# A change to a kernel

A Trainium2 kernel in raw Bass. Each change is traced through the code before it is run; then its result is given, and at the end why.

## The inputs

The reference program's inputs, by name, type and shape:

~~~text
L0_attn_x: float32 [1, 2048, 512]
L0_attn_ln1_g: float32 [512]
L0_attn_ln1_b: float32 [512]
L0_attn_ln2_g: float32 [512]
L0_attn_ln2_b: float32 [512]
L0_attn_tm_g: float32 [512]
L0_attn_tm_b: float32 [512]
L0_attn_time_decay: float32 [512]
L0_attn_time_first: float32 [512]
L0_attn_Wk: float32 [512, 512]
L0_attn_Wv: float32 [512, 512]
L0_attn_Wr: float32 [512, 512]
L0_attn_Wo: float32 [512, 512]
L0_attn_bo: float32 [512]
L0_attn_cm_g: float32 [512]
L0_attn_cm_b: float32 [512]
L0_attn_Wck: float32 [512, 2048]
L0_attn_Wcv: float32 [2048, 512]
L0_attn_Wcr: float32 [512, 512]
L0_ffn_gate_w: float32 [512, 32]
L0_ffn_e_bias: float32 [32]
L0_ffn_Wu: float32 [32, 512, 256]
L0_ffn_Wd: float32 [32, 256, 512]
L0_ffn_Wsu: float32 [512, 1024]
L0_ffn_Wsd: float32 [1024, 512]
~~~

## The kernel

This version passes the check below. Parts that the changes do not touch are left out, as marked.

~~~python
import concourse.bass as bass
from concourse import mybir
from contextlib import ExitStack
F = mybir.dt.float32
R = mybir.dt.float32r
HALF = mybir.dt.float16
I32 = mybir.dt.int32
U32 = mybir.dt.uint32
ALU = mybir.AluOpType
ACT = mybir.ActivationFunctionType
AX = mybir.AxisListType.X
P = 128
T, H = 2048, 512
NT = T // P
BT = 4
NB = NT // BT
BLK = BT * P
# ... lines 18 to 20 left out
SI = 1024
NSI = SI // P
# ... lines 23 to 25 left out
SLOT_TILES = T * TOPK // P + E
GROUP = 12
GROUP_MUL, GROUP_SHIFT = (1 << 17) // GROUP + 1, 17
PACK = 6
OWNER_BITS = 5
assert E == 1 << OWNER_BITS and SLOT_TILES % GROUP == 0 and GROUP % 4 == 0
assert all(n * GROUP_MUL >> GROUP_SHIFT == n // GROUP and n * GROUP_MUL < 1 << 24 for n in range(SLOT_TILES))
KB = 1024
SBUF0 = 16512
class Steps:
    def __init__(self, engine, sem, base=0):
        self.engine, self.sem, self.base, self.k = engine, sem, base, 0
    def do(self, instruction):
        self.k += 1
        instruction.then_inc(self.sem, 1)
        return self.k
    def sync(self, apart=False):
        (wait_apart if apart else type(self.engine).wait_ge)(self.engine, self.sem, self.base + self.k)
def wait_apart(engine, sem, value):
    engine.wait_ge(sem, value)
    engine.nop(nofuse=True)
def program(nc, a, out, scratch):
    ctx = ExitStack()
    sem_names = {}
    def sem(name):
        if name not in sem_names:
            sem_names[name] = ctx.enter_context(nc.semaphore(name))
        return sem_names[name]
    def at(name, shape, dt, kb):
        return nc.alloc_sbuf_tensor_at(name, shape, dt, offset=SBUF0 + int(kb * KB))
    with ctx:
        z_d = scratch("z_d", [T, H])
# ... lines 58 to 64 stand in the diff
        open_rows = shx_d[T - BLK:T].rearrange("(n p) (u d) -> p n u d", p=P, u=2)
        ident = at("ident", [P, P], F, 200.5)
        onesq = at("onesq", [P, P], F, 201)
        sbc = at("sbc", [P, H], F, 201.5)
        tf = at("tf", [P, C], F, 203.5)
        ages = at("ages", [P, NT], F, 203.5625)
        mean0 = at("mean0", [P, NT], F, 203.625)
        rstd0 = at("rstd0", [P, NT], F, 203.6875)
        zrow = at("zrow", [P, H], HALF, 203.75)
        nsc = at("nsc", [P, 16, BT], F, 204.75)
        nsci = at("nsci", [P, 2, BT], I32, 205)
        bns = at("bns", [P, BT, 6], F, 205.0625)
        bna = at("bna", [P, BT, 2], F, 205.1875)
        tri = at("tri", [P, P], HALF, 205.25)
        ones16 = at("ones16", [P, P], HALF, 205.5)
        wck = [[at(f"wck_{s}{q}", [P, C, BLK], R, 32 * n + 8 * q) for q in range(4)] for n, s in enumerate(("hi", "lo"))]
        wcr = [at(f"wcr_{s}", [P, C, H], R, 64 + 8 * n) for n, s in enumerate(("hi", "lo"))]
        g1b = at("g1b", [P, 2, H], F, 196.5)
        tdb = at("tdb", [P, H], F, 182)
        bob = at("bob", [P, H], F, 205.75)
        wo = at("wo", [P, C, H], F, 8)
        dec = at("dec", [P, 8, H], F, 16)
        pv = at("pv", [P, C, H], F, 16)
        tmp0 = at("tmp0", [P, BT, H], F, 24)
        xq = at("xq", [P, 8, H], F, 48)
        wv = at("wv", [P, C, H], F, 120)
        ages_row = at("ages_row", [P, T], F, 128)
        unused = at("unused", [P, T], F, 172.5)
        xs = at("xs", [P, C, BLK + 1], F, 186)
        mix = [[at(f"mix_{s}{n}", [P, C, BLK], R, kb) for s, kb in zip(("hi", "lo"), kbs)]
               for n, kbs in enumerate(((136, 144), (128, 172.5)))]
        wr = [at(f"wr_{s}", [P, C, H], R, kb) for s, kb in (("hi", 152.5), ("lo", 164.5))]
        wcv = [[at(f"wcv_{s}{n}", [P, C, H], R, kb) for s, kb in zip(("hi", "lo"), kbs)]
               for n, kbs in enumerate(((80, 88), (128, 172.5)))]
        mx = [at(f"mx{n}", [P, C, BLK], F, kb) for n, kb in enumerate((144, 172.5))]
        raws = {name: at(f"raw_{name}", [P, C, H], F, kb) for name, kb in (
# ... lines 101 to 103 left out
        zo = [at(f"zo{n}", [P, H], F, kb) for n, kb in enumerate((162.5, 194.5))]
        chain_f = at("chain_f", [P, 3, 12], F, 184)
        chain_i = at("chain_i", [P, 2, 12], I32, 184.25)
        tm_g, tm_b, decay, tf_g, om_g, tf_b, dsum, dwb, vm = (at(name, [P, C], F, 184.5 + n / 32) for n, name in enumerate(
# ... lines 108 to 110 left out
        bns0, bns1 = (at(name, [P, 4, 6], F, 185 + n / 4) for n, name in enumerate(("bns0", "bns1")))
        bna0, bna1 = (at(name, [P, 4, 2], F, 185.125 + n / 4) for n, name in enumerate(("bna0", "bna1")))
# ... lines 113 to 117 left out
        xcT = [at(f"xcT_{s}", [P, C, BLK + 1], R, 136 + 8.0625 * n) for n, s in enumerate(("hi", "lo"))]
        rc = at("rc", [P, BT, H], F, 152.5)
        ra = at("ra", [P, 2, BLK], F, 160.5)
        ksp = [at(f"ksp_{s}", [P, 2, BLK], R, 164.5 + 4 * n) for n, s in enumerate(("hi", "lo"))]
        hT = [at(f"hT_{c}", [P, 2, BLK], R, kb) for c, kb in enumerate((172.5, 176.5, 196, 186))]
# ... lines 123 to 128 left out
        wsu = [at(f"wsu_{s}", [P, C, SI], R, 16 * n) for n, s in enumerate(("hi", "lo"))]
        hT3 = at("hT3", [P, 2, C, BLK], R, 96)
        wsd = [at(f"wsd_{s}", [P, NSI, H], R, 32 + 16 * n) for n, s in enumerate(("hi", "lo"))]
# ... lines 132 to 134 left out
        big = [at(f"big{n}", [P, NT, E], F, kb) for n, kb in enumerate((186, 188, 190, 192, 196, 198))]
# ... lines 136 to 140 left out
        iota_q = at("iota_q", [P, SLOT_TILES], F, 181)
        token = at("token", [P, NT], F, 181.375)
        four = at("four", [P, NT], F, 181.4375)
        before = at("before", [P, GROUPS, GROUPS], F, 181.5)
        top8 = at("top8", [P, NT, 8], F, 181.5625)
        ebias = at("ebias", [P, E], F, 200)
        small = at("small", [P, 8, NT * GROUPS], F, 182.1875)
        smi = at("smi", [P, 2, NT * GROUPS], I32, 184.1875)
        slot_i = at("slot_i", [P, TOPK, NT], I32, 184.6875)
        share = at("share", [P, NT, E], F, 158.5)
        ends_i = at("ends_i", [P, E], I32, 185.1875)
        owner_i = at("owner_i", [P, SLOT_TILES], I32, 185.3125)
        passes_i = at("passes_i", [P, 2], I32, 185.6875)
        rows_i = at("rows_i", [P, SLOT_TILES + GROUP], I32, 94.875)
        spare = at("spare", [P, SLOT_TILES], F, 207)
        hot_f = at("hot_f", [P, NT, SLOT_TILES], HALF, 194)
        WSLOTS = 8
        w8 = at("w8", [P, WSLOTS, C * EI + EI // P * H], F, 96)
        wu8, wd8 = w8[:, :, 0:C * EI], w8[:, :, C * EI:]
        XRING, YRING = 12, 6
        xg = [at(f"xg{n}", [P, H + E], F, 201 if n == XRING - 1 else 2.125 * (n % 6) + (185.75 if n < 6 else 80))
              for n in range(XRING)]
        xT4 = at("xT4", [P, 2, C * P], F, 180.5)
        a4 = at("a4", [P, 2, EI], F, 203.125)
        wus = [at(f"wus{n}", [P, C * EI], F, kb) for n, kb in enumerate((90.625, 160.5))]
        aT4 = at("aT4", [P, 2, 2, EI], R, 164.5)
        yo = [at(f"yo{n}", [P, H], F, kb) for n, kb in enumerate((172.5, 174.5, 176.5, 178.5, 198.5, 205.125))]
        wd_hi = [at(f"wd_hi{n}", [P, EI // P * H], R, kb) for n, kb in enumerate((72, 64, 168.5))]
        wd_lo = [at(f"wd_lo{n}", [P, EI // P * H], R, kb) for n, kb in enumerate((68, 76))]
# ... lines 170 to 177 stand in the diff
        def rsqrt_of(dve, st, v, y, half, magic, t):
            st.do(nc.vector.tensor_scalar(half, v.bitcast(I32), 1, None, ALU.logical_shift_right))
            st.sync()
            st.do(nc.vector.tensor_scalar(magic, half, -1.0, float(0x5F3759DF), ALU.mult, ALU.add))
            guess = magic.bitcast(F)
            for _ in range(3):
                st.sync()
                st.do(nc.vector.scalar_tensor_tensor(out=t, in0=guess, scalar=-0.5, in1=guess, op0=ALU.mult, op1=ALU.mult))
                st.sync()
                st.do(nc.vector.tensor_tensor(t, t, v, ALU.mult))
                st.sync()
                st.do(nc.vector.scalar_tensor_tensor(out=y, in0=t, scalar=1.5, in1=guess, op0=ALU.add, op1=ALU.mult))
                guess = y
            st.sync()
        def rsqrt(dve, st, v, y):
            rsqrt_of(dve, st, v, y, nsci[:, 0], nsci[:, 1], nsc[:, 15])
        STATS_STEPS = 2 * BT + 1
        def stats(dve, st, src, eps):
            for j in range(BT):
                st.do(nc.vector.bn_stats(bns[:, j], src[:, j]))
            st.sync(apart=True)
            for j in range(BT):
                st.do(nc.vector.bn_aggr(bna[:, j], bns[:, j]))
            st.sync()
            st.do(nc.vector.tensor_scalar(nsc[:, 1], bna[:, :, 1], eps, None, ALU.add))
            st.sync()
        SETS = ((0, 1), (2, 3, 4, 5), (6, 7, 8, 9), (10, 11, 12, 13), (14, 15))
        f1_flat = f1[:].rearrange("p a j d -> p (a j) d")
# ... lines 206 to 222 left out
        def dve_lo(dve, name):
            hi, lo = SPLITS[name]
            dve.wait_ge(sem("whi"), split_count(name))
            nc.vector.tensor_tensor(flat(lo), flat(raws[name]), flat(hi), ALU.subtract).then_inc(sem("wlo"), 1)
        def dve_params(dve, st):
# ... lines 228 to 231 left out
            st.do(nc.vector.tensor_tensor(om_g[:], tm_g[:], tf_g[:], ALU.subtract))
            st.do(nc.vector.tensor_copy(xs[:, :, 0:1], tf_b[:].unsqueeze(2)))
# ... lines 234 to 238 left out
        def dve_set(dve, st, g, middle=None):
# ... lines 240 to 243 left out
            for k, tile in enumerate(prev):
                st.do(nc.vector.bn_stats(bns1[:, k], xt(tile)))
            for k, tile in enumerate(cur):
                if tile == 1:
                    dve.wait_ge(sem("x1_in"), 16)
                elif tile % 2 == 0:
                    dve.wait_ge(sem(f"part_in{tile // 2}"), 16)
# ... lines 251 to 272 left out
            if cur:
# ... lines 274 to 276 left out
                for k, tile in enumerate(cur):
                    st.do(nc.vector.scalar_tensor_tensor(out=xt(tile), in0=xt(tile), scalar=bna0[:, k, 0:1],
                                                         in1=g1b[:, 0], op0=ALU.subtract, op1=ALU.mult))
# ... lines 280 to 282 left out
                for k, tile in enumerate(cur):
# ... lines 284 to 297 left out
        def pool_mix_lo(pool, b):
            hi, lo = mix[b % 2]
            for c in range(C):
                pool.wait_ge(sem("mixhi_in"), b * C + c + 1)
                nc.gpsimd.tensor_tensor(lo[:, c], mx[b % 2][:, c], hi[:, c], ALU.subtract).then_inc(sem("mixlo_in"), 1)
# ... lines 303 to 367 left out
        def stage1_scalar(act):
            for n, v in enumerate(("ln1_g", "ln1_b")):
# ... lines 370 to 428 left out
        def stage1_gpsimd(pool):
            nc.gpsimd.iota(ages[:], [[-P, NT]], base=T - 1, channel_multiplier=-1,
                           allow_small_or_imprecise_dtypes=True).then_inc(sem("ages_in"), 1)
            nc.gpsimd.iota(ages_row[:], [[1, T]], base=0, channel_multiplier=0,
# ... lines 433 to 435 left out
            nc.gpsimd.memset(zrow[:], 0.0).then_inc(sem("cst"), 1)
# ... lines 437 to 475 left out
        def pe_beta(pe):
            pe.wait_ge(sem("wv_in"), 16)
            pe.wait_ge(sem("pt_in"), 16 * 4)
            for h in range(C):
                for c in range(C):
                    i = nc.tensor.matmul(bank[7][:, h * P:(h + 1) * P], wv[:, c, h * P:(h + 1) * P],
                                         tm_b[:, c:c + 1].to_broadcast([P, P]),
# ... lines 483 to 526 left out
        def split_product(dst, lhs, rhs, n):
            parts = [(0, 0), (0, 1), (1, 0)]
            for c in range(n):
                for k, (l, r) in enumerate(parts):
# ... lines 531 to 541 left out
        def sp_raw(sp, name, rows):
            sp.dma_start(raws[name][:], rows).then_inc(sem(raw_loaded(name)[0]), 16)
        def sp_x(sp, n):
            sp.dma_start((f1_flat if n < 4 else xq[:])[:, 2 * (n % 4):2 * (n % 4) + 2], x_pairs[n]).then_inc(sem(f"part_in{n}"), 16)
# ... lines 546 to 558 left out
        def stage1_sync(sp):
# ... lines 560 to 563 left out
            for name, credit in (("u_in", 4), ("h_st", 16), ("kc_free", 2), ("klo_in", 2), ("vc_done", 2),
# ... lines 565 to 582 left out
            for n, v in enumerate(("ln2_g", "ln2_b", "cm_g", "cm_b")):
# ... lines 584 to 605 left out
        def xx(b, j):
            return f1[:, bass.ds(b & 1, 1), j].rearrange("p a d -> p (a d)")
        def dve_front_x(dve, b, x0=tmp):
            st = Steps(dve, sem("front_dve"), b * FRONT - (0 if isinstance(b, int) and b == 0 else BT))
            wait_apart(dve, sem("x2_in"), 32 if isinstance(b, int) else 16 * b + 16)
            if not isinstance(b, int):
                wait_apart(dve, sem("ht_st"), 16 * C * (b - 1) + 16)
                wait_apart(dve, sem("lg_in"), b - 1)
            for j in range(BT):
                st.do(nc.vector.tensor_scalar(x0[:, j], xx(b, j), mean0[:, bass.ds(b * BT + j, 1)],
                                              rstd0[:, bass.ds(b * BT + j, 1)], ALU.subtract, ALU.mult))
            return st
        def dve_front(dve, b, st=None, x0=tmp, before=()):
            if st is None:
                st = dve_front_x(dve, b)
            opening = isinstance(b, int) and b == 0
# ... lines 622 to 635 left out
            for n in (0, 2):
# ... lines 637 to 641 left out
                for j in range(BT):
                    st.do(nc.vector.scalar_tensor_tensor(out=to[:, j], in0=src[:, j], scalar=bna[:, j, 0:1],
                                                         in1=g2b[:, n], op0=ALU.subtract, op1=ALU.mult))
# ... lines 645 to 653 left out
        def dve_lo_xc(dve, b, first=False):
            for c in range(C):
                dve.wait_ge(sem("hiT_in"), b * C + c + 1)
                nc.vector.tensor_tensor(xcT[1][:, c, 1:BLK + 1], bank[TURNED[-1][c] if first else 6 + c % 2][:], xcT[0][:, c, 1:BLK + 1],
                                        ALU.subtract).then_inc(sem("loT_in"), 1)
# ... lines 659 to 663 left out
        def dve_tail_b(dve, b):
# ... lines 665 to 669 left out
            stats(dve, st, f1[:, bass.ds(b & 1, 1)].rearrange("p a j d -> p (a j) d"), EPS_OUT)
            rsqrt(dve, st, nsc[:, 1], nsc[:, 2])
            for j in range(BT):
                nc.vector.tensor_scalar(hb[:, j], xx(b, j), bna[:, j, 0:1], nsc[:, 2, j:j + 1],
                                        ALU.subtract, ALU.mult).then_inc(sem("h_in"), 1)
            dve.wait_ge(sem("h_in"), b * BT + BT)
            assert st.k == TAIL, (st.k, TAIL)
        def dve_lo_h(dve, b):
            for c in range(C):
                dve.wait_ge(sem("hiTH_in"), b * C + c + 1)
                nc.vector.tensor_tensor(hT[c][:, 1], bank[6 + c % 2][:], hT[c][:, 0],
                                        ALU.subtract).then_inc(sem("loTH_in"), 1)
        def stage2_vector(dve, front):
# ... lines 683 to 692 left out
            nc.vector.tensor_tensor(gw[:, :, 1], gwf[:], gw[:, :, 0], ALU.subtract).then_inc(sem("gwlo"), 1)
# ... lines 694 to 737 left out
        def act_inner_up(act, n, i, kc):
            act.wait_ge(sem("kc_in"), n + 1)
            act.wait_ge(sem("klo_in"), n + 1)
            nc.scalar.activation(ra[:, i % 2], bank[kc + i % 2][:], ACT.Relu).then_inc(sem("kc_free"), 1)
            act.wait_ge(sem("kc_free"), n + 3)
            nc.scalar.activation(ra[:, i % 2], ra[:, i % 2], ACT.Square).then_inc(sem("sq"), 1)
        def act_inner_hi(act, n, i):
            act.wait_ge(sem("sq"), n + 1)
            act.wait_ge(sem("vc_done"), n + 1)
            nc.scalar.activation(ksp[0][:, i % 2], ra[:, i % 2], ACT.Copy).then_inc(sem("khi_in"), 1)
# ... lines 748 to 758 left out
        def act_router_behind(act, b, i):
# ... lines 760 to 762 left out
            if i == TH_AT + 2:
                wait_apart(act, sem("tsc_in"), b + 1)
                nc.scalar.activation(scores[:, bass.ds(b * BT, BT)].rearrange("p j e -> p (j e)"), bank[6][:, 0:BT * E],
                                     ACT.Sigmoid).then_inc(sem("sc_in"), 1)
        EARLY = {0: "wcv2", 1: "wck1", 2: "wck2", 3: "wck3", 5: "wcv3"}
        def act_block2(act, b, first=False, last=False):
# ... lines 769 to 779 left out
        def stage2_scalar(act):
# ... lines 781 to 784 left out
            act_block2(act, NB - 1, last=True)
        def pool_inner(pool, n, i):
            pool.wait_ge(sem("khi_in"), n + 1)
            nc.gpsimd.tensor_tensor(ksp[1][:, i % 2], ra[:, i % 2], ksp[0][:, i % 2],
                                    ALU.subtract).then_inc(sem("klo_in"), 1)
        def stage2_gpsimd(pool):
            with pool.Fori(0, NB) as b:
                for i in range(NCI):
                    pool_inner(pool, b * NCI + i, i)
# ... lines 794 to 797 left out
        def pe_inner_down(pe, n, i, last, rhs, to=0, rows=range(BT)):
            pe.wait_ge(sem("klo_in"), n + 3)
            for j in rows:
                for k, (l, r) in enumerate(((0, 0), (0, 1), (1, 0))):
                    m = nc.tensor.matmul(bank[to + j][:], ksp[l][:, i % 2, j * P:(j + 1) * P], rhs(r),
                                         start=i == 0 and k == 0, stop=i == last and k == 2)
                if to and i == last:
                    m.then_inc(sem("sum3"), 1)
            if not (to and i == last) and rows[-1] == BT - 1:
# ... lines 807 to 849 left out
        def pe_turn_xc(pe, b, c):
            opening = isinstance(b, int) and b == 0
            rows = tmp0 if opening else f2
# ... lines 853 to 859 left out
            for j in range(BT):
                m = nc.tensor.transpose(to[:, j * P:(j + 1) * P], rows[:, j, c * P:(c + 1) * P], ident[:])
            m.then_inc(sem("trT_in"), 1)
        def pe_block2(pe, b, first=False, last=False):
# ... lines 864 to 871 left out
            def down(i, rows=range(BT)):
# ... lines 873 to 875 left out
                pe_inner_down(pe, b * NCI + i, i, NCI - 1, lambda s: vring[:, i % 4, s * H:(s + 1) * H], rows=rows)
# ... lines 877 to 882 left out
            for i in (NCI - 2, NCI - 1):
                if not last:
# ... lines 885 to 888 left out
        def stage2_tensor(pe):
# ... lines 890 to 894 left out
            pe_block2(pe, NB - 1, last=True)
        hT_rows = hT_d.rearrange("b p s c t -> b c p s t")
        def sp_tail2(sp, b):
            wait_apart(sp, sem("xp_in"), b * BT + BT)
            sp.dma_start(xp_rows[bass.ds(b, 1)].rearrange("a p j d -> p (a j) d"),
                         f1[:, bass.ds(b & 1, 1)].rearrange("p a j d -> p (a j) d")).then_inc(sem("xp_st"), 16)
            wait_apart(sp, sem("h_in"), b * BT + BT)
            sp.dma_start(h_rows[bass.ds(b, 1)].rearrange("a p j d -> p (a j) d"), hb[:]).then_inc(sem("h_st"), 16)
        def sp_hT(sp, b):
            for c in range(C):
                wait_apart(sp, sem("loTH_in"), 8 + b * C + c + 1)
                sp.dma_start(hT_rows[bass.ds(b, 1), c].rearrange("a p s t -> p (a s) t"),
                             hT[c][:].bitcast(F)).then_inc(sem("ht_st"), 16)
        def sp_block2(sp, b, first=False, last=False):
# ... lines 909 to 915 left out
            if not last:
# ... lines 917 to 919 left out
                sp.dma_start(f2[:], z_rows[bass.ds(b + 1, 1)].rearrange("a p j d -> p (a j) d")).then_inc(sem("zl_in"), 16)
            for i in range(4):
                ring(i)
            if not first:
                sp_tail2(sp, b - 1)
                if not last:
                    wait_apart(sp, sem("xp_st"), 16 * b)
                    sp.dma_start(f1[:, bass.ds((b + 1) & 1, 1)].rearrange("p a j d -> p (a j) d"),
                                 x_rows[bass.ds(b + 1, 1)].rearrange("a p j d -> p (a j) d")).then_inc(sem("x2_in"), 16)
# ... lines 929 to 940 left out
        def stage2_sync(sp):
# ... lines 942 to 945 left out
            sp_block2(sp, NB - 1, last=True)
        N3 = NB * NCI
        def pe_block3(pe, b, router=False, between={}):
            pe.wait_ge(sem("hb_in"), 16 * b + 16)
            def down(i, rows=range(BT)):
# ... lines 951 to 956 left out
                pe_inner_down(pe, N3 + b * NSI + i, i, NSI - 1, lambda s: wsd[s][:, i], rows=rows)
            rhs = lambda s, c: hTb[:, bass.ds(b & 1, 1), s, c].rearrange("p a t -> p (a t)")
            def up(i):
                pe.wait_ge(sem(f"wsu_lo{i // 4}"), i % 4 // 2 + 1)
                pe_inner_up(pe, N3 + b * NSI + i, i, wsu, rhs)
            for i in range(NSI):
                pe_inner(pe, NB - 1, i, N3 + b * NSI + i, up, down, router, NB * BT)
# ... lines 964 to 967 left out
            down(NSI - 2)
            down(NSI - 1)
# ... lines 970 to 997 left out
        def lo3(engine, ops, *parts):
            for which, k in parts:
                engine.wait_ge(sem("w3hi"), ORDER3.index((which, k)) + 1)
                hi, src = part3(0, which, k)
                ops.tensor_tensor(part3(1, which, k)[0], src, hi, ALU.subtract).then_inc(sem(f"ws{which}_lo{k // 2}"), 1)
        LATE3 = {2: 4, 3: 5, 4: 6, 5: 7}
        def act_block3(act, b, router=False, last=False):
            for i in range(NSI):
                act_inner(act, N3 + b * NSI + i, i, NB - 1 if router else None)
# ... lines 1007 to 1010 left out
            if not last:
                act_rows3(act, b, router)
        def act_rows3(act, b, router=False):
            act.wait_ge(sem("vc_done"), 2 + N3 + (b + 1) * NSI)
# ... lines 1015 to 1019 left out
        def stage3_scalar(act):
# ... lines 1021 to 1023 left out
            act_block3(act, 2, last=True)
        def pool_numbers(pool):
# ... lines 1026 to 1030 left out
            nc.gpsimd.iota(spare[:], [[0, SLOT_TILES // 2], [P, 2]], base=T + 1, channel_multiplier=1,
# ... lines 1032 to 1036 left out
        def pool_block3(pool, b, first=False, last=False):
            for i in range(NSI):
                pool_inner(pool, N3 + b * NSI + i, i)
# ... lines 1040 to 1043 left out
                if last and i == NSI - 2:
                    first_gathers(pool, 0, 3)
            if last:
                first_gathers(pool, 3, XRING - 3)
        def stage3_gpsimd(pool):
            pool_block3(pool, 0, first=True)
            pool_block3(pool, 1)
            pool_block3(pool, NB - 2, last=True)
# ... lines 1052 to 1061 left out
        wu_rows = a["L0_ffn_Wu"].rearrange("e (c p) i -> e p c i", p=P)
        wd_rows = a["L0_ffn_Wd"].rearrange("e (c p) i -> e p c i", p=P)
        def load_up(sp, e, s):
            sp.dma_start(wu8[:, s].rearrange("p (c n) -> p c n", c=C),
                         wu_rows[bass.ds(e, 1)].rearrange("a p c i -> p (a c) i")).then_inc(sem(f"w4_in{s % 4}"), 16)
        def load_down(sp, e, s):
            sp.dma_start(wd8[:, s].rearrange("p (c n) -> p c n", n=H),
                         wd_rows[bass.ds(e, 1)].rearrange("a p c i -> p (a c) i")).then_inc(sem(f"w4_in{s % 4}"), 16)
        def load(sp, e, s):
            load_up(sp, e, s)
            load_down(sp, e, s)
        def landed(sp, r, s):
            wait_apart(sp, sem(f"w4_in{s}"), 32 * r + 32)
            sp.sem_inc(sem("win"), 1)
        def first_experts(sp):
            sp.wait_ge(sem("wsu_lo1"), 2)
            sp.wait_ge(sem("wsd_lo1"), 2)
            sp.wait_ge(sem("lg_in"), NB)
            sp.wait_ge(sem("xp_st"), 16 * NB)
            for s in range(4):
                load(sp, s, s)
        def second_experts(sp):
            for s in range(4):
                landed(sp, 0, s)
            for s in range(4, WSLOTS - 1):
                load(sp, s, s)
        def eighth_expert(sp):
            sp.wait_ge(sem("rows_in"), 1)
            sp.wait_ge(sem("share_st"), 16)
# ... lines 1091 to 1096 stand in the diff
            sp.wait_ge(sem("ht_st"), 16 * C + 16)
            sp.wait_ge(sem("rcp_in"), NB * BT)
            sp_hTb(sp, 0)
            sp_raw3(sp, 2)
            sp_tail2(sp, NB - 1)
            sp_raw3(sp, 3)
            sp_hT(sp, NB - 1)
            sp.wait_ge(sem("hb_in"), 16)
            sp.wait_ge(sem("vc_done"), 2 + N3)
            sp_hTb(sp, 1)
            for n in range(BT):
                for u in range(2):
                    sp.dma_start(open_rows[:, n, u], zrow[:].bitcast(F)).then_inc(sem("spare_st"), 16)
            for b in range(NB - 1):
                if b == 0:
                    sp.wait_ge(sem("kc_in"), N3 + NSI)
                    sp.wait_ge(sem("hb_in"), 16 * 2)
                    sp_hTb(sp, 2)
                if b == 1:
                    first_experts(sp)
                    sp.wait_ge(sem("share_in"), 1)
                    sp.wait_ge(sem("h_st"), 16 * NB + 16)
                    sp.dma_start(share_rows, share[:]).then_inc(sem("share_st"), 16)
                    second_experts(sp)
                if b == 2:
                    eighth_expert(sp)
                sp.wait_ge(sem("sh_in"), (b + 1) * BT)
                sp.dma_start(shx_rows[b], so[:]).then_inc(sem("bs_st"), 16)
        def routing_vector(dve):
# ... lines 1126 to 1136 left out
            per_tile = lambda m: m.unsqueeze(2).to_broadcast([P, NT, E])
            tt(sfc, sc, ebias[:].unsqueeze(1).to_broadcast([P, NT, E]), ALU.add)
# ... lines 1139 to 1152 left out
            other, own = gs.unsqueeze(2).to_broadcast(shape4), gs.unsqueeze(3).to_broadcast(shape4)
# ... lines 1154 to 1158 left out
            tt(eq4, eq4, before[:].unsqueeze(1).to_broadcast(shape4), ALU.mult)
# ... lines 1160 to 1163 left out
            tt(g8, g8, small[:, 1].unsqueeze(2).to_broadcast([P, NT * GROUPS, 8]), ALU.mult)
# ... lines 1165 to 1171 left out
            ones_row = onesq[:, 0:1].to_broadcast([P, NT * E])
# ... lines 1173 to 1177 left out
            tt(room, small[:, 3, 0:NT], room, ALU.subtract)
# ... lines 1179 to 1192 left out
            tt(wb, wb, per_tile(four[:]), ALU.subtract)
# ... lines 1194 to 1210 left out
            tt(first, ends, tiles_of, ALU.subtract)
# ... lines 1212 to 1214 left out
            tt(wc, wc, first.unsqueeze(1).to_broadcast([P, NT, E]), ALU.add)
# ... lines 1216 to 1226 left out
            for k in range(TOPK):
# ... lines 1228 to 1230 left out
                st.do(v.tensor_tensor(hot_p[:, k % 2], iota_p[:].unsqueeze(1).to_broadcast([P, NT, P]),
                                      col(r).unsqueeze(2).to_broadcast([P, NT, P]), ALU.is_equal))
                shape_q = [P, NT, SLOT_TILES]
                run(v.tensor_tensor(hot_f[:], iota_q[:].unsqueeze(1).to_broadcast(shape_q),
                                    col(q).unsqueeze(2).to_broadcast(shape_q), ALU.is_equal))
                v.tensor_tensor(hot_q[:, k % 2], hot_f[:], token[:].unsqueeze(2).to_broadcast(shape_q),
                                ALU.mult).then_inc(sem("hot_in"), 1)
                dve.wait_ge(sem("hot_in"), k + 1)
            for m in range(SLOT_TILES // E):
                sh = [P, E, E]
                run(v.tensor_tensor(cmp4[:], ends.unsqueeze(1).to_broadcast(sh),
                                    iota_q[:, m * E:(m + 1) * E].unsqueeze(2).to_broadcast(sh), ALU.is_le))
# ... lines 1243 to 1260 left out
            filled, row = (small[:, n:n + 2].rearrange("p a b -> p (a b)")[:, 0:SLOT_TILES] for n in (0, 2))
            run(v.tensor_copy(filled, bank[6][:, 0:SLOT_TILES]))
            run(v.scalar_tensor_tensor(out=row, in0=filled, scalar=0.0, in1=spare[:], op0=ALU.is_equal, op1=ALU.mult))
            run(v.scalar_tensor_tensor(out=row, in0=filled, scalar=-1.0, in1=row, op0=ALU.add, op1=ALU.add))
            st.do(v.memset(rows_i[:, SLOT_TILES:], 0))
            st.sync()
            v.tensor_copy(rows_i[:, 0:SLOT_TILES], row).then_inc(sem("rows_in"), 1)
            for s in range(XRING):
                if s == 6:
                    dve.wait_ge(sem("kc_in"), N3 + 2 * NSI)
                v.memset(xg[s][:], 0.0).then_inc(sem("xg_zero"), 1)
        N4 = N3 + (NB - 1) * NSI
        def passes_of(engine):
            return engine.value_load(passes_i[0:1, 0:1], min_val=E // GROUP - 1, max_val=PASSES - 1)
        PASSES = SLOT_TILES // GROUP
        def owners(engine, g, n=GROUP):
            for k in range(n):
                if k % PACK == 0:
                    word = engine.value_load(owner_i[0:1, bass.ds(g + k, 1)], min_val=0,
                                             max_val=(1 << OWNER_BITS * PACK) - 1)
                yield k, (word >> OWNER_BITS * (k % PACK)) & E - 1
        def owners_apart(engine, g, n):
            for k in range(n):
                j = k % (PACK - 2)
                if j == 0:
                    word = engine.value_load(owner_i[0:1, bass.ds(g + k - 2, 1)], min_val=0,
# ... lines 1287 to 1292 left out
        def slot_of(ring, e):
            return ring[:, bass.ds(e & WSLOTS - 1, 1)].rearrange("p a n -> p (a n)")
        def wd_parts(t):
            return wd_hi[(t + 1) % 3][:], wd_lo[t % 2][:]
        def up3(pe, i):
            pe_inner_up(pe, N4 + i, i, wsu, lambda s, c: hT3[:, s, c], kc=6)
        def down3(pe, i):
            pe_inner_down(pe, N4 + i, i, NSI - 1, lambda s: wsd[s][:, i], to=2)
        def stage4_tensor(pe, down2):
            def tin(i, t, u):
                s = t % XRING
                pe.wait_ge(sem(f"xg_in{s}"), x_count(i, t))
                pe.wait_ge(sem("xt4"), GROUP * i + t + 1)
# ... lines 1306 to 1321 left out
                pe.wait_ge(sem("wl4"), g + 1)
# ... lines 1323 to 1325 left out
            def step(i, t, more=True):
                g, u = GROUP * i + t, t % 2
                up(g, u)
                if more:
                    tin(i, t + 2, u)
                down(g - 2, u, t - 2)
            down2(NSI - 2)
            pe.wait_ge(sem("owner_in"), 1)
            passes = passes_of(pe)
            pe.wait_ge(sem("rows_in"), 1)
            tin(0, 0, 0)
            tin(0, 1, 1)
            down2(NSI - 1)
            pe.wait_ge(sem("kc_free"), N4 + 2)
            up(0, 0)
            tin(0, 2, 0)
            up(1, 1)
            tin(0, 3, 1)
            pe.wait_ge(sem("sh_in"), (NB - 1) * BT)
            with pe.Fori(0, PASSES - 1) as i, pe.If(i < passes):
                for k in range(GROUP):
                    step(i, 2 + k)
            n = GROUP - 2
            for k in range(n):
                step(passes, 2 + k, more=k < n - 2)
            final = GROUP * passes + GROUP - 1
            pe.wait_ge(sem("hb_in"), 16 * (NB - 1 + PIECES))
            up3(pe, 0)
            down(final - 1, 0, GROUP - 2)
            up3(pe, 1)
            down(final, 1, GROUP - 1)
            for i in range(2, NSI):
                up3(pe, i)
# ... lines 1359 to 1364 stand in the diff
                act.wait_ge(sem("u4"), g + 1)
                nc.scalar.activation(xT4[:, u], bank[6 + u][:], ACT.Copy).then_inc(sem("xt4"), 1)
            def relu(g, u):
                act.wait_ge(sem("u4"), g + 3)
                act.wait_ge(sem("al4"), g + 1)
                nc.scalar.activation(a4[:, u], bank[4 + u][:, 0:EI], ACT.Relu).then_inc(sem("r4"), 1)
            def a_hi(g, u):
                act.wait_ge(sem("s4"), g + 1)
                act.wait_ge(sem("d4"), g + 1)
                nc.scalar.activation(aT4[:, u, 0], a4[:, u], ACT.Copy).then_inc(sem("ah4"), 1)
            def w_hi(g, t, e):
                if not (isinstance(g, int) and g < 3):
                    act.wait_ge(sem("d4"), g)
                wait_apart(act, sem("win"), e + 1)
                nc.scalar.activation(wd_parts(t)[0], slot_of(wd8, e), ACT.Copy).then_inc(sem("wh4"), 1)
            def take_y(i, t, u, e, first=False):
# ... lines 1381 to 1387 stand in the diff
                g, u = GROUP * i + t, t % 2
                relu(g, u)
                if more:
                    x_in(g + 2, u)
                a_hi(g - 1, 1 - u)
                w_hi(g, t, e)
                take_y(i, t - 2, u, before, first)
            act.wait_ge(sem("owner_in"), 1)
            passes = passes_of(act)
            early = first_owners(act, YRING + 2)
            act.wait_ge(sem("kc_in"), N4)
            w_hi(0, 0, early[0])
# ... lines 1400 to 1406 stand in the diff
            w_hi(1, 1, early[1])
            relu(1, 1)
            x_in(3, 1)
            act.wait_ge(sem("bs_st"), 16 * NB)
            for t in range(2, YRING + 2):
                step(0, t, early[t - 2], early[t], first=True)
            with act.Fori(0, PASSES - 1) as i, act.If(i < passes):
                for k, before, e in owners_apart(act, GROUP * i + YRING + 2, GROUP):
                    step(i, YRING + 2 + k, before, e)
            n = GROUP - YRING - 2
            for k, before, e in owners_apart(act, GROUP * passes + YRING + 2, n + 2):
                t = YRING + 2 + k
                if k < n:
                    step(passes, t, before, e, more=k < n - 2)
                else:
                    if k == n:
                        a_hi(GROUP * passes + GROUP - 1, 1)
                    act_inner_up(act, N4 + k - n, k - n, kc=6)
                    take_y(passes, t - 2, t % 2, before)
                    act_inner_hi(act, N4 + k - n, k - n)
        def stage4_vector(dve):
            def w_copy(t, e):
                wait_apart(dve, sem("win"), e + 1)
                nc.vector.tensor_copy(wus[t % 2][:], slot_of(wu8, e)).then_inc(sem("wc4"), 1)
            def square4(g, u):
                dve.wait_ge(sem("r4"), g + 3)
                nc.vector.tensor_tensor(a4[:, u], a4[:, u], a4[:, u], ALU.mult).then_inc(sem("s4"), 1)
            def a_lo(g, u):
                dve.wait_ge(sem("ah4"), g + 1)
                nc.vector.tensor_tensor(aT4[:, u, 1], a4[:, u], aT4[:, u, 0], ALU.subtract).then_inc(sem("al4"), 1)
            def w_lo(g, t, e):
                hi, lo = wd_parts(t)
                dve.wait_ge(sem("d4"), g + 1)
                dve.wait_ge(sem("wh4"), g + 1)
                nc.vector.tensor_tensor(lo, slot_of(wd8, e), hi, ALU.subtract).then_inc(sem("wl4"), 1)
            def step(g, t, e, ahead, more=True):
                square4(g, t % 2)
                if more:
                    w_copy(t, ahead)
                a_lo(g - 1, 1 - t % 2)
                w_lo(g, t, e)
            dve.wait_ge(sem("owner_in"), 1)
            passes = passes_of(dve)
            early = first_owners(dve, 4)
            w_copy(0, early[0])
            w_lo(0, 0, early[0])
            dve.wait_ge(sem("klo_in"), N4 + 2)
            w_copy(1, early[1])
            square4(0, 0)
            w_copy(2, early[2])
            square4(1, 1)
            w_copy(3, early[3])
            a_lo(0, 0)
            w_lo(1, 1, early[1])
            with dve.Fori(0, PASSES - 1) as i, dve.If(i < passes):
                for k, e, ahead in owners_apart(dve, GROUP * i + 4, GROUP):
                    step(GROUP * i + 2 + k, 2 + k, e, ahead)
            rest, n = GROUP * passes, GROUP - 2
# ... lines 1465 to 1470 stand in the diff
                                    in_offset=bass.IndirectOffsetOnAxis(ap=row.bitcast(U32), axis=0),
                                    bounds_check=T - 1, oob_is_err=False).then_inc(sem(f"xg_in{t % XRING}"), 16)
        def first_gathers(pool, first, n):
            if first == 0:
                pool.wait_ge(sem("rows_in"), 1)
                pool.wait_ge(sem("h_st"), 16 * NB + 16)
                pool.wait_ge(sem("share_st"), 16)
            for t in range(first, first + n):
                pool.wait_ge(sem("xg_zero"), t + 1)
                gather(pool, t, rows_i[:, t:t + 1])
        def stage4_gpsimd(pool):
# ... lines 1482 to 1491 stand in the diff
                nc.gpsimd.tensor_copy(tile[:, at:at + n], rows_i[:, bass.ds(first, n)]).then_inc(sem(name), 1)
            def landed_rows(i, first):
                for s in range(first, first + HALF_PASS):
                    wait_apart(pool, sem(f"xg_in{s}"), x_count(i, s))
            def first_pass():
                for k in range(GROUP):
                    add_rows(0, k, rows_i[:, k:k + 1])
                    gather(pool, k, rows_i[:, GROUP + k:GROUP + k + 1])
                    if k == HALF_PASS:
                        for n in range(2):
                            copy_rows(idc, "idc_in", HALF_PASS * n, HALF_PASS, 2 * GROUP + HALF_PASS * n)
                            copy_rows(idy, "idy_in", HALF_PASS * n, HALF_PASS, GROUP + HALF_PASS * n)
            def whole_pass(i, last=False):
                for k in range(GROUP):
                    if k in (0, HALF_PASS):
                        if not last:
                            wait_apart(pool, sem("idc_in"), 2 * i + k // HALF_PASS)
                        wait_apart(pool, sem("idy_in"), 2 * i + k // HALF_PASS)
                    if k == 3:
                        copy_rows(idy, "idy_in", HALF_PASS, HALF_PASS, GROUP * i + HALF_PASS)
                        if not last:
                            landed_rows(i, HALF_PASS)
                            copy_rows(idc, "idc_in", HALF_PASS, HALF_PASS, GROUP * i + GROUP + HALF_PASS)
                    if k == 9 and not last:
# ... lines 1516 to 1528 stand in the diff
            with pool.Fori(1, PASSES - 1) as i, pool.If(i < passes):
                whole_pass(i)
            whole_pass(passes, last=True)
        def stage4_sync(sp):
            sp.wait_ge(sem("owner_in"), 1)
            with sp.Fori(1, E // WSLOTS) as r:
                for s in range(WSLOTS):
                    end = sp.value_load(ends_i[0:1, bass.ds(WSLOTS * r + s - WSLOTS, 1)], min_val=1, max_val=SLOT_TILES)
                    wait_apart(sp, sem("u4"), end + 2)
                    landed(sp, 2 * r + s // 4 - 1, s % 4)
                    load_up(sp, WSLOTS * r + s, s)
                    wait_apart(sp, sem("d4"), end + 2)
                    load_down(sp, WSLOTS * r + s, s)
            for s in range(4):
                landed(sp, E // 4 - 1, s)
            end = sp.value_load(ends_i[0:1, E - WSLOTS + 1:E - WSLOTS + 2], min_val=1, max_val=SLOT_TILES)
            for n in range(PIECES):
                wait_apart(sp, sem("d4"), end + 2 + 2 * n)
                s, c = n // 2, slice(n % 2 * 2, n % 2 * 2 + 2)
                sp.dma_start(hT3[:, s, c].bitcast(F), hT_d[NB - 1][:, s, c]).then_inc(sem("hb_in"), 16)
        part_rows = lambda m: m[0:T - BLK].rearrange("(p n r) d -> p n (r d)", p=P, n=PARTS)
# ... lines 1550 to 1559 stand in the diff
                sp.dma_start(part_rows(out[0])[:, n], last[0][:, n]).then_inc(sem("o_st"), 16)
            for j in range(BT):
                sp.wait_ge(sem("o5"), PARTS + 1 + j + 1)
                sp.dma_start(rest_rows(out[0])[:, j], rest[0][:, j]).then_inc(sem("o_st"), 16)
# ... lines 1564 to 1572 stand in the diff
                dve.wait_ge(sem("sum3"), j + 1)
                nc.vector.tensor_tensor(rest[0][:, j], rest[0][:, j], bank[2 + j][:], ALU.add).then_inc(sem("o5"), 1)
        def stage5_scalar(act):
# ... lines 1576 to 1582 stand in the diff
            stage1_sync(sp)
            stage2_sync(sp)
            stage3_sync(sp)
            stage4_sync(sp)
            stage5_sync(sp)
        @block.gpsimd
        def _(pool):
            stage1_gpsimd(pool)
            stage2_gpsimd(pool)
            stage3_gpsimd(pool)
            stage4_gpsimd(pool)
            stage5_gpsimd(pool)
        @block.scalar
        def _(act):
            stage1_scalar(act)
            stage2_scalar(act)
            stage3_scalar(act)
            stage4_scalar(act)
            stage5_scalar(act)
        @block.vector
        def _(dve):
            front = stage1_vector(dve)
            stage2_vector(dve, front)
            routing_vector(dve)
            stage4_vector(dve)
            stage5_vector(dve)
        @block.tensor
        def _(pe):
            stage1_tensor(pe)
# ... lines 1612 to 1614 left out
def kernel(**inputs):
# ... lines 1616 to 1625 left out
    out = nc.dram_tensor("out", (1, T, H), _mybir.dt.float32, kind="ExternalOutput").ap()
# ... lines 1627 to 1629 left out
~~~

## The check

Each version is built for the chip and then run in the instruction-level simulator with its race detector on. The run must end, and the outputs must be finite and agree with the reference within bounds. A version can fail by a data race, a semaphore race, a deadlock, NaN or inf, wrong values, a read of memory that it has not written, or a refusal by the build. The simulator fills memory that was never written with NaN and refuses most reads of bytes that still belong to an earlier tile.

## Change 1, to the kernel above

~~~diff
--- before.py
+++ after.py
@@ -58,7 +58,8 @@
         wcv_d = scratch("wcv_d", [NCI, P, 2 * H])
         h_d = scratch("h_d", [T, H + E])
         hT_d = scratch("hT_d", [NB, P, 2, C, BLK])
-        res_d, shx_d = (scratch(name, [T + 2 * P, H]) for name in ("res_d", "shx_d"))
+        SUMS = 3
+        res_d, shx_d, add_d = sums = [scratch(name, [T + 2 * P, H]) for name in ("res_d", "shx_d", "add_d")]
         z_rows, xp_rows, h_rows = (m.rearrange("(b j p) d -> b p j d", j=BT, p=P) for m in (z_d, res_d[0:T], h_d[:, 0:H]))
         share_rows = h_d[:, H:H + E].rearrange("(n p) e -> p n e", p=P)
         shx_rows = shx_d[0:T].rearrange("(b j p) d -> b p j d", j=BT, p=P)
@@ -170,8 +171,8 @@
         idc = at("idc", [P, GROUP], I32, 94.625)
         idy = at("idy", [P, GROUP], I32, 94.75)
         PARTS = 6
-        last = [at(f"last{n}", [P, PARTS, 2 * H], F, kb) for n, kb in enumerate((112, 136))]
-        rest = [at(f"rest{n}", [P, BT, H], F, kb) for n, kb in enumerate((64, 72))]
+        last = [at(f"last{n}", [P, PARTS, 2 * H], F, kb) for n, kb in enumerate((112, 136, 172.5))]
+        rest = [at(f"rest{n}", [P, BT, H], F, kb) for n, kb in enumerate((64, 72, 80))]
         bank = [ctx.enter_context(nc.psum_tensor(f"bank{i}", [P, 512], F)) for i in range(8)]
         block = ctx.enter_context(nc.Block())
         RSQRT_STEPS = 2 + 9
@@ -1091,6 +1092,8 @@
             load(sp, WSLOTS - 1, WSLOTS - 1)
         def stage3_sync(sp):
             sp.dma_start(ebias[:], a["L0_ffn_e_bias"].partition_broadcast(P)).then_inc(sem("eb_in"), 16)
+            zero = zrow[:].bitcast(F).unsqueeze(1).to_broadcast([P, 2 * NT, H // 2])
+            sp.dma_start(add_d[0:T].rearrange("(p n) (u d) -> p (n u) d", p=P, u=2), zero).then_inc(sem("spare_st"), 16)
             sp.wait_ge(sem("trT_in"), NB * C)
             sp_raw3(sp, 0)
             sp_raw3(sp, 1)
@@ -1359,6 +1362,8 @@
                 down3(pe, i - 2)
             down3(pe, NSI - 2)
             down3(pe, NSI - 1)
+        def scattered(i, k):
+            return 16 * GROUP // SUMS * i + 16 * (k // SUMS)
         def stage4_scalar(act):
             def x_in(g, u):
                 act.wait_ge(sem("t4"), g + 1)
@@ -1381,7 +1386,7 @@
                 g = GROUP * i + t
                 act.wait_ge(sem("d4"), g + 3)
                 if not first:
-                    act.wait_ge(sem(f"y_st{u}"), (g - u) * 8 - 8 * YRING + 16)
+                    act.wait_ge(sem(f"y_st{t % SUMS}"), scattered(i, t - YRING) + 16)
                 nc.scalar.activation(yo[t % YRING][:], bank[u][:], ACT.Copy,
                                      scale=xg[t % XRING][:, bass.ds(H + e, 1)]).then_inc(sem("y4"), 1)
             def step(i, t, before, e, more=True, first=False):
@@ -1400,7 +1405,7 @@
             x_in(0, 0)
             x_in(1, 1)
             act_rows3(act, NB - 2)
-            act.wait_ge(sem("spare_st"), 16 * 2 * BT)
+            act.wait_ge(sem("spare_st"), 16 * 2 * BT + 16)
             relu(0, 0)
             x_in(2, 0)
             a_hi(0, 0)
@@ -1465,6 +1470,10 @@
             for k, e, ahead in owners_apart(dve, rest + 4, n):
                 step(rest + 2 + k, 2 + k, e, ahead, more=k < n - 2)
             a_lo(rest + GROUP - 1, 1)
+            for i in range(2):
+                dve.wait_ge(sem("khi_in"), N4 + i + 1)
+                nc.vector.tensor_tensor(ksp[1][:, i % 2], ra[:, i % 2], ksp[0][:, i % 2],
+                                        ALU.subtract).then_inc(sem("klo_in"), 1)
         HALF_PASS, PIECES = GROUP // 2, 4
         def gather(pool, t, row):
             pool.indirect_dma_start(out=xg[t % XRING][:], out_offset=None, in_=h_d,
@@ -1482,10 +1491,10 @@
             def add_rows(i, k, row):
                 g = GROUP * i + k
                 wait_apart(pool, sem("y4"), g + 3)
-                u = k % 2
-                if not isinstance(g, int) or g > 1:
-                    wait_apart(pool, sem(f"y_st{u}"), (g - u) * 8)
-                pool.indirect_dma_start(out=(res_d, shx_d)[u], out_offset=bass.IndirectOffsetOnAxis(ap=row.bitcast(U32), axis=0),
+                u = k % SUMS
+                if not isinstance(g, int) or g >= SUMS:
+                    wait_apart(pool, sem(f"y_st{u}"), scattered(i, k))
+                pool.indirect_dma_start(out=sums[u], out_offset=bass.IndirectOffsetOnAxis(ap=row.bitcast(U32), axis=0),
                                         in_=yo[k % YRING][:], in_offset=None, bounds_check=T - 1, oob_is_err=False,
                                         compute_op=ALU.add).then_inc(sem(f"y_st{u}"), 16)
             def copy_rows(tile, name, at, n, first):
@@ -1516,13 +1525,11 @@
                         copy_rows(idy, "idy_in", 0, HALF_PASS, GROUP * i + GROUP)
                         landed_rows(i + 1, 0)
                         copy_rows(idc, "idc_in", 0, HALF_PASS, GROUP * i + 2 * GROUP)
-                    if last and k == GROUP - 1:
-                        pool_inner(pool, N4, 0)
                     add_rows(i, k, idy[:, k:k + 1])
                     if not last:
                         gather(pool, k, idc[:, k:k + 1])
             passes = passes_of(pool)
-            pool.wait_ge(sem("spare_st"), 16 * 2 * BT)
+            pool.wait_ge(sem("spare_st"), 16 * 2 * BT + 16)
             pool.wait_ge(sem("bs_st"), 16 * NB)
             pool.wait_ge(sem("xp_st"), 16 * NB)
             first_pass()
@@ -1550,10 +1557,11 @@
         rest_rows = lambda m: m[T - BLK:T].rearrange("(j p) d -> p j d", p=P)
         def stage5_sync(sp):
             passes = passes_of(sp)
-            for u, rows in enumerate((res_d, shx_d)):
-                wait_apart(sp, sem(f"y_st{u}"), 8 * GROUP * passes + 8 * GROUP)
+            for u, rows in enumerate(sums):
+                wait_apart(sp, sem(f"y_st{u}"), scattered(passes, GROUP))
                 for n in range(PARTS):
                     sp.dma_start(last[u][:, n], part_rows(rows)[:, n]).then_inc(sem(f"part_in{n}"), 16)
+            for u, rows in enumerate(sums):
                 sp.dma_start(rest[u][:], rest_rows(rows)).then_inc(sem(f"part_in{PARTS}"), 16)
             for n in range(PARTS):
                 sp.wait_ge(sem("o5"), n + 1)
@@ -1564,9 +1572,13 @@
             sp.wait_ge(sem("o_st"), 16 * (PARTS + BT))
         def stage5_vector(dve):
             for n in range(PARTS):
-                dve.wait_ge(sem(f"part_in{n}"), 16 + 32)
+                dve.wait_ge(sem(f"part_in{n}"), 16 + 16 * SUMS)
+                nc.vector.tensor_tensor(last[1][:, n], last[1][:, n], last[2][:, n], ALU.add).then_inc(sem("s5"), 1)
+                dve.wait_ge(sem("s5"), n + 1)
                 nc.vector.tensor_tensor(last[0][:, n], last[0][:, n], last[1][:, n], ALU.add).then_inc(sem("o5"), 1)
-            dve.wait_ge(sem(f"part_in{PARTS}"), 16 + 32)
+            dve.wait_ge(sem(f"part_in{PARTS}"), 16 + 16 * SUMS)
+            nc.vector.tensor_tensor(rest[1][:], rest[1][:], rest[2][:], ALU.add).then_inc(sem("s5"), 1)
+            dve.wait_ge(sem("s5"), PARTS + 1)
             nc.vector.tensor_tensor(rest[0][:], rest[0][:], rest[1][:], ALU.add).then_inc(sem("o5"), 1)
             dve.wait_ge(sem("o5"), PARTS + 1)
             for j in range(BT):
@@ -1576,7 +1588,8 @@
             for i in range(2, NSI):
                 act_inner(act, N4 + i, i, kc=6)
         def stage5_gpsimd(pool):
-            for i in range(1, NSI):
+            pool.wait_ge(sem("klo_in"), 2 + N4 + 2)
+            for i in range(2, NSI):
                 pool_inner(pool, N4 + i, i)
         @block.sync
         def _(sp):
~~~

### Trace

1. Hunks in order.
 - Third DRAM sum `add_d`, list `sums`, `SUMS = 3`.
 - `last[2]` at 172.5 and `rest[2]` at 80 are added.
 - stage3_sync fills `add_d[0:T]` from `zrow` with +16 on `spare_st`.
 - `scattered(i, k)` is new; `take_y` waits on `y_st{t % SUMS}`.
 - The two `spare_st` waits become 144.
 - stage4_vector gains two `ksp[1]` subtractions; the pool's `pool_inner(pool, N4, 0)` goes.
 - `add_rows` rotates over three sums.
 - stage5_sync loops over `sums`; `rest` loads move into a second loop.
 - stage5_vector adds three terms with `s5`.
 - stage5_gpsimd starts at 2 behind `klo_in`.

2. Zero fill. `zrow` is [P, 512] fp16, 1 KiB; bitcast it is 256 fp32, so the broadcast is [P, 32, 256]. The destination `"(p n) (u d) -> p (n u) d"` with p=128, n=16, u=2 is also [P, 32, 256]. Only a source step is 0, which the Trainium skill allows. Rows T and above of `add_d` are not filled, but the scatter drops them by `bounds_check=T - 1` and `part_rows`/`rest_rows` stop at T. Can `a4` (203.125 up) overwrite `zrow` (203.75) during the fill? `spare_st` gets 8 increments from `open_rows` plus one: 144. The scalar queue waits `16 * 2 * BT + 16` = 144 before `relu(0, 0)`, and the pool waits 144 before `first_pass()`. Closed. Whether sync earlier waited for the memset of `zrow` is in left-out lines.

3. Scatter counts. `scattered(i, k)` = 64i + 16(k//3). In pass 0, k=0,1,2 skip the wait; k=3 waits `y_st0` >= 16, k=11 waits `y_st2` >= 48. Pass 1, k=0 waits 64: four earlier scatters. Final total per sum is 64(passes+1), equal to `scattered(passes, GROUP)`. No two scatters into one sum are in flight, so accumulates do not collide.

4. `take_y(i, t)` reuses `yo[t % 6]`, read by scatter t-6. `t % 3` equals `(t-6) % 3`, and `scattered(i, t-6)+16` counts that scatter: t=6 waits `y_st0` >= 16, t=17 waits `y_st2` >= 64i+64, tile 11 of pass i. Correct.

5. The moved `klo_in`. `klo_in` carries a credit of 2 (`("klo_in", 2)`), so it stands at N4+2 before the tail. The vector queue adds two; the pool waits `2 + N4 + 2` = N4+4 and then continues at i=2. The two engines' increments are therefore ordered. Is there a cycle? Vector finishes `a_lo(rest + GROUP - 1, 1)` before waiting `khi_in` >= N4+1. `act_inner_hi(N4)` follows `take_y` of tile 10, which needs `down(final - 1)`, which needs vector work of tile 10 already issued. Tile 11 needs `a_hi(final)`, issued at `k == n`, and `up3(pe, 1)`. No cycle. Operands are SBUF, legal for VectorE.

6. `last[2]`: 6·1024·4 = 24 KiB, 172.5 to 196.5, over `yo`, `xT4`, `ends_i`, `owner_i`, `passes_i`, `xg0` to `xg5`. It is written after `y_st2` is full, tile 11 (k=11). Tile 11's scatter follows its `take_y`, its `down`, its `up` and its transposes, so `xT4`, `xg` and `yo` are finished; tiles 9 and 10 have been waited for just before. `passes_of(sp)` reads its register first. `rest[2]`, 80 to 88, over `xg6` to `xg9`, comes later still. Closed.

7. `last[0]` and `last[1]` keep their addresses, but their gates moved. Formerly `y_st1` ended with odd tile 11; now the last k with k % 3 == 1 is 10, and `y_st0` ends with 9. `last[1]` is 136 to 160. `w8` starts at 96. From `a4` and the `wd_hi` spacing EI is 256, so a slot is 2048 fp32, 8 KiB; slots 5, 6, 7 are 136 to 160, with `wd8` of slot 7 at 156 to 160, exactly `last[1][:, 5]`. Who still reads those slots when scatter 10 has landed?

8. Readers for tile 11 (g = final).
 - `w_hi` runs on scalar in `step`, before `take_y` of tile 9: ordered.
 - `w_copy` feeds `up(final)`, issued by PE before `down(final-2)`; scatter 10 is behind that: ordered.
 - `w_lo`: `dve.wait_ge(sem("d4"), g + 1)`. `take_y` waits `g + 3` for `down(g)`, so g+1 is `down(g-2)`, tile 9. It then reads `slot_of(wd8, e)`.

9. Does anything make scatter 10 wait for `w_lo(final)`? Scatter 10 waits `y4`, after `take_y` of tile 10, which waits for `down(final-1)`. `down(g)` waits `wl4` >= g+1: `w_lo` of tile 10 only. Tile 10's `a_lo` is issued in vector's step for tile 11 before `w_lo`, so `al4` of tile 10 does not cover it either. On scalar before `take_y(10)`: `a_hi(final)` waits `s4`, which is `square4(final)`, again ahead of `w_lo` in the step; `act_inner_up(N4)` waits `klo_in` >= N4+1, already met. On the pool the only such links are `y4`, `y_st1` of tile 7 and `idy_in`; the removed `pool_inner` sat before k=11 and is not a link. Sync's earlier waits concern tile 9's scatter and weight loads. Only `down(final)` waits for this `w_lo`, and that gates scatter 11, `y_st2`, waited for after the `last[1]` DMAs are issued.

10. Which slot does tile 11 use? Owners are five bits in expert order; the final tile should belong to the last expert, 31, or be padding clipped to it; 31 & 7 = 7. The clip itself is left out. Then `w_lo` reads 156 to 160 while the DMA of `last[1][:, 5]` may write it. The Trainium skill says engines are independent and only semaphores order them. Timing would usually let the read go first, since a scatter takes about two microseconds, so values would likely survive, but the order is not established.

11. Does `last[0]` (112 to 136, slots 2 to 4) suffer too, behind tile 9? Tiles 10 and 11 should use slots 6 or 7, so the bytes differ.

12. stage5_vector: `part_in` thresholds 16+48 = 64 match three loads of 16 over the earlier 16. `s5` reaches n+1 per part, then PARTS+1. Closed.

13. Weighing: counts, zero fill, handover of `klo_in` and the new buffers hold. The fault is the early overwrite of slot 7's down weights by `last[1]`, gated on tile 10's scatter while tile 11's `w_lo` reads them unordered. A detector that goes by ordering should report a data race; a detector that needs actual overlap in time might not.

Verdict before the run: it fails with a data race (chance of passing: 35 in 100).

### Result

The version failed with a data race.

~~~text
RaceCondition: Single-core race (core 0)
WRITE(last1_216) without proper synchronization with prior op READ(w8_184) which is DVE instruction #1185, but this WRITE is only synchronized with DVE instructions through #1184. The current op is SDMA packets on HWDGE queue of SP (qSPDynamicHW) engines 0,1,2,3,4,5,6,7,8,9,10,11,12,13,14,15 (#250 on engine 0).
Prior Instruction I-6433 : DVE TensorTensor out=[dt.float32r@wd_lo1_212_set:[[1024, 128], [1, 1024]]] in=[dt.float32@w8_184_set:R[DVE_tmp_6446][[16384, 128], [1, 1024]], dt.float32r@wd_hi0_208_set:[[1024, 128], [1, 1024]]] op=AluOpType.subtract  update:S[wl4]++1
Current Instruction I-1042 :  SP DMACopy out=[dt.float32@last1_216_set+5120:[[6144, 128], [1, 1024]]] in=[dt.float32@shx_d_set+5120:[[6144, 128], [1, 1024]]] queue=qSPDynamicHW mode=Copy oob_is_err=True cce_op=AluOpType.bypass single_packet=False ant_dge_precooked=True  update:S[part_in5]+=16
~~~

## Trying a fix

Steps 7 to 10 found this fault: READ(w8_184) is `w_lo` of the final tile, DVE #1185, and WRITE(last1_216) at +5120 is `last[1][:, 5]` filled from `shx_d`. SP is ordered only through #1184. A repair can put SP behind the final `wl4` increment.

~~~diff
--- before.py
+++ after.py
@@ -1558,4 +1558,5 @@
         def stage5_sync(sp):
             passes = passes_of(sp)
+            wait_apart(sp, sem("wl4"), GROUP * passes + GROUP)
             for u, rows in enumerate(sums):
                 wait_apart(sp, sem(f"y_st{u}"), scattered(passes, GROUP))
~~~

`wl4` rises once per tile from zero, so 12 * passes + 12 includes the final `w_lo`, before any load into `last[0]` or `last[1]`. That `w_lo` waits for `d4` and `wh4`, and the weights and `hT3` pieces were issued earlier on sync, so no cycle appears. Remaining risk lies in what the race hid: `last[2]` over old tiles, the shared `klo_in`, and left-out lines. Their printed counts hold. Chance of passing: 88 in 100.

The patched version passed the check.

The pass confirms that sync was missing an order behind the last `w_lo`. The patch supplies it, so the fault is cured, though the version was not run on a chip. It adds more order than needed: the loads of `last[0]` wait too, though the last `w_lo` reads none of the bytes they write. The wait could stand before the `last[1]` loads alone, or `last[1]` could wait for `y_st2`. That `wl4` starts at zero rests partly on left-out lines.

## Why change 1 failed

Engines run independently and only semaphores order them, as the Trainium skill states, so a load over `w8` needs a path from its last reader. Before the change `u = k % 2` ended `y_st1` with tile 11, whose `down(final)` waits for the last `w_lo`; that chain protected the slot. A chip may be harmed without it, but the overwrite needs a late `w_lo`.

The trace in hindsight. The forecast was right. Steps 7 to 10 decided it. One false step: step 9 says "Sync's earlier waits concern tile 9's scatter and weight loads"; sync also waits `d4` up to `end + 2 + 2 * n`, that is `end + 8` with n = 3, for the `hT3` pieces. That does not cover tile 11: `down(final)` would bring `d4` to final + 3, but the tensor queue waits on `hb_in` for all four pieces before `up3(pe, 0)`, which stands ahead of `down(final)`. So the step's conclusion stands. The result settles the doubt in step 13 about the detector. Step 10 guessed slot 7, since the clip is left out. The patched version passed without touching the counts, the zero fill or the `klo_in` handover, which bears out what the trace found of them.

To carry over. When scatters are spread over more semaphores and a buffer load is gated on one of them, find the last tile that each semaphore now covers, and check that every reader of the bytes the load overwrites is ordered before that load, through that tile's scatter or by a wait of its own.
